# A change to a kernel

A Trainium2 kernel in raw Bass. Each change is traced through the code before it is run; then its result is given, and at the end why.

## The inputs

The reference program's inputs, by name, type and shape:

~~~text
L0_attn_a_x: float32 [2, 1024, 128]
L0_attn_a_ln1_w: float32 [128]
L0_attn_a_ln2_w: float32 [128]
L0_attn_a_w_in: float32 [256, 128]
L0_attn_a_w_gate: float32 [256, 128]
L0_attn_a_a_param: float32 [256]
L0_attn_a_w_a: float32 [256, 256]
L0_attn_a_w_out: float32 [128, 256]
L0_attn_a_w_mlp_gate: float32 [512, 128]
L0_attn_a_w_mlp_up: float32 [512, 128]
L0_attn_a_w_mlp_down: float32 [128, 512]
L0_attn_b_Wq: float32 [128, 128]
L0_attn_b_Wk: float32 [128, 128]
L0_attn_b_Wv: float32 [128, 128]
L0_attn_b_rel_bias_table: float32 [511, 16]
L0_attn_b_ln_gamma: float32 [128]
L0_attn_b_ln_beta: float32 [128]
L0_ffn_wi: float32 [512, 128]
L0_ffn_bi: float32 [512]
L0_ffn_wo: float32 [128, 512]
L0_ffn_bo: float32 [128]
L0_ffn_lora_A: float32 [8, 16, 128]
L0_ffn_lora_B: float32 [8, 512, 16]
L0_ffn_gate_w: float32 [8, 128]
L0_ffn_gate_b: float32 [8]
~~~

## The kernel

This version passes the check below. Parts that the changes do not touch are left out, as marked.

~~~python
import numpy as np
import concourse.bass as bass
from concourse import mybir
from contextlib import ExitStack
FP32 = mybir.dt.float32
BF16 = mybir.dt.bfloat16
ALU = mybir.AluOpType
ACT = mybir.ActivationFunctionType
AXX = mybir.AxisListType.X
P = 128
NB = 2
S = 1024
NT = S // P
HALF = S // 2
TH = NT // 2
BLOCKS = [(b, h) for b in range(NB) for h in range(2)]
REC = 2
FC = 4
NE, RANK = 8, 16
UW = P + NE
NH, HD = 16, 8
GH = 4
GW = GH * HD
NG = NH // GH
GROUPS = NB * NG
BUFS = 3
NPART = 3
STACK = NPART * NPART * HD
DEPTH = STACK + NPART
VW = 32
BIASW = 512
LAST = 510
LN_EPS, RMS_EPS = 1e-5, 1e-6
SCALE = float(P) ** -0.5
UNDERFLOW = -87.336544
N_CONSTS = 5 + NE
ONE_PAIR = float(np.array([0x3F803F80], np.uint32).view(np.float32)[0])
N_REC, N_MLP, N_FFN0, N_ATTN, N_OUT, N_FFN1 = range(6)
# ... lines 39 to 61 stand in the diff
        jobs += [(f"Trec.{b}.{h}", "act") for h in range(2)]
        for kind in ("XI", "G", "A"):
            for x, y in ((0, 0), (0, 1), (1, 0), (1, 1)):
                h, c = (y, x) if kind == "A" else (x, y)
                jobs.append((f"{kind}.{b}.{h}.{c}", "act"))
# ... lines 67 to 71 left out
    for q in range(len(BLOCKS) + 2):
        if q < 4:
            b, h = BLOCKS[q]
            for c in range(FC):
                jobs += [(f"MG.{b}.{h}.{c}", "dve"), (f"MU.{b}.{h}.{c}", "dve")]
        if 1 <= q < 5:
# ... lines 78 to 107 stand in the diff
MAXES = GH * NT
FIRST = 2
EARLY = 10
NEXT_MAXES = [("max", 1, k) for k in range(EARLY, MAXES)]
AFTER_NEXT = [("max", 2, 0), ("turn", 1, 0)] + [("max", 2, k) for k in range(1, EARLY)]
# ... lines 113 to 118 stand in the diff
LOGITS_STEP, ROUTE_STEP = 11, 13
def ring_of(left):
    return (RING_LAST, RING_BEFORE_LAST, RING)[min(left, 2)]
def ring_needs(items, k):
    kind, d, _ = items[k]
    made_from = {"turn": ("max", d, MAXES - 1), "bias_turn": ("bias", d, 0)}.get(kind)
    return max(k - 1, items.index(made_from) + 1 if made_from in items else 0)
def build(nc, x_in, out, w, tab):
    ctx = ExitStack()
    with ctx:
        def sb(name, shape, dt=FP32):
            return ctx.enter_context(nc.sbuf_tensor(name, shape, dt))
        def sem(name):
            return ctx.enter_context(nc.semaphore(name))
# ... lines 133 to 144 left out
        woT = sb("woT", [P, FC, P])
# ... lines 146 to 150 left out
        wqkvT = sb("wqkvT", [P, 3, P])
# ... lines 152 to 155 left out
        ones = sb("ones", [P, P])
        rank_of = sb("rank_of", [P, NE])
        one_pair = sb("one_pair", [P, 1])
        neghalf = sb("neghalf", [P, 2 * TH])
# ... lines 160 to 166 left out
        v_all = x1[:].rearrange("p b t c -> p (b t c)").rearrange("p (g t c) -> p g t c", g=GROUPS, t=NT)
# ... lines 168 to 170 left out
        veps = sb("veps", [P, NB, 2, 2 * TH])
        rstd = sb("rstd", [P, NB, 2, 2 * TH])
        msq = sb("msq", [P, NB, NT])
        hT = sb("hT", [P, NB, S])
        oT = sb("oT", [P, NB, S])
        DENSE = 11 * S
        TAIL = 8 * S
        arena = sb("arena", [P, NB * DENSE + TAIL])
        def carve(start, *shapes):
            tiles_ = []
            for shape in shapes:
                size = 1
                for n in shape:
                    size *= n
                flat = arena[:, start:start + size]
                axes = " ".join(f"a{i}" for i in range(len(shape)))
                tiles_.append(flat.rearrange(f"p ({axes}) -> p {axes}", **{f"a{i}": n for i, n in enumerate(shape)}) if len(shape) > 1 else flat)
                start += size
            return tiles_
        rec, mlp, moe = [], [], []
# ... lines 191 to 203 stand in the diff
                                                     ("lg", "ls", "ls2", "ex", "key", "pick0", "pick1", "pickd"))
        m1, m2, k1, k2, esum, ersum, e2, val = (sb(n, [P, NB, NT]) for n in ("m1", "m2", "k1", "k2", "esum", "ersum", "e2", "val"))
        cs = sb("cs", [P, NB, P])
        negmax = sb("negmax", [P, BUFS, GH * NT])
        nm_rest = sb("nm_rest", [GH * NT, P])
# ... lines 209 to 213 left out
        banks = ctx.enter_context(nc.psum_tensor("banks", [P, 8, HALF], FP32))
        def slot_of(n):
            return banks[:, 2 * (n % 2):2 * (n % 2) + 2, :]
        def score_bank(g, n):
            return banks[:, 4 + (g * STEPS * GH + n) % 3, :]
        pv_bank = banks[:, 7, :]
        w_small = sem("w_small")
        w_rec, w_mlp, w_ffn, w_att, bo2_ready, k_ones = (sem(n) for n in ("w_rec", "w_mlp", "w_ffn", "w_att", "bo2_ready", "k_ones"))
# ... lines 222 to 224 left out
        filled, act_emptied, dve_emptied = sem("filled"), sem("act_emptied"), sem("dve_emptied")
        stats_ready, rstd_ready, norm_ready = sem("stats_ready"), sem("rstd_ready"), sem("norm_ready")
        one_minus_sq, root_ready, y_ready, gate_sig = sem("one_minus_sq"), sem("root_ready"), sem("y_ready"), sem("gate_sig")
        logits_ready, exps_ready, second_ready, exp2_ready = (sem(n) for n in ("logits_ready", "exps_ready", "second_ready", "exp2_ready"))
        h_ready = sem("h_ready")
        qk_high, qk_mid, qk_low = sem("qk_high"), sem("qk_mid"), sem("qk_low")
        qk_stored = [sem(f"qk_stored{b}") for b in range(NB)]
        products_loaded = [[sem(f"products_loaded{n}{h}") for h in range(GH)] for n in range(BUFS)]
        bias_loaded, varying_ready, v_ready = sem("bias_loaded"), sem("varying_ready"), sem("v_ready")
        ring_filled, ring_emptied, negmax_split = sem("ring_filled"), sem("ring_emptied"), sem("negmax_split")
        negmax_loaded = sem("negmax_loaded")
        scores_filled, exp_done, pv_done, pv_out = sem("scores_filled"), sem("exp_done"), sem("pv_done"), sem("pv_out")
# ... lines 237 to 246 left out
        def emptied(name):
            engine, k = EMPTYING[name]
            return (act_emptied if engine == "act" else dve_emptied), k
# ... lines 250 to 255 left out
        def _(sp):
# ... lines 257 to 265 left out
            for dst, src in ((wqkvT[:], rows_of(w["wqkvT"])), (gamma[:], w["gamma"].broadcast_to([P, P])),
                             (beta[:], w["beta"].broadcast_to([P, P])), (t_last[:], w["t_last"].broadcast_to([P, GROUPS * GH]))):
                sp.dma_start(dst, src).then_inc(w_att, 16)
            def store_parts(b):
                for k in range(4):
# ... lines 271 to 277 stand in the diff
                    head = bass.ds(G * GW + h * HD, HD)
                    for i in range(NPART):
                        rows = slice(i * NPART * HD, (i + 1) * NPART * HD)
                        sp.dma_start(qs[rows, buf, h, :], scratch[0, i, head, :].unsqueeze(0).broadcast_to([NPART, HD, S])).then_inc(products_loaded[buf][h], 16)
# ... lines 282 to 317 left out
        def _(pool):
            pool.dma_start(x0[:, 1], x_tiles(x_in, 1)).then_inc(x_loaded[1], 16)
            pool.memset(ident[:], 0.0).then_inc(zeroed, 1)
            pool.memset(neghalf[:], -0.5).then_inc(consts, 1)
            pool.memset(ones[:], 1.0).then_inc(consts, 1)
# ... lines 323 to 328 left out
                               pattern=[[-1, P]], channel_multiplier=1).then_inc(consts, 1)
            pool.wait_ge(consts, N_CONSTS)
# ... lines 331 to 337 stand in the diff
                pool.wait_ge(rstd_ready, 2 * NORM_AT[N_REC, b] + 2)
                for t in range(NT):
                    last = pool.tensor_scalar(z[:, b, t, :], x0[:, b, t, :], mv[:, b, t, 0:1], rstd[:, b, t // TH, t % TH:t % TH + 1],
                                              ALU.subtract, ALU.mult)
                last.then_inc(z_ready, 1)
# ... lines 343 to 345 left out
            def v_copy(G, buf):
                pool.tensor_copy(vpg[:, buf, :, :, 0:HD], v_all[:, bass.ds(G, 1), :, :].rearrange("p o t (h d) -> p (o t) h d", d=HD)).then_inc(v_ready, 1)
            pool.wait_ge(*emptied("R0.1.1"))
            pool.memset(vpg, 0.0).then_inc(zeroed, 1)
# ... lines 350 to 379 left out
        def _(act):
            for dst, src in ((ln1_w[:], w["ln1_w"]), (a_param[:], w["a_param"]), (ln2_w[:], w["ln2_w"]), (bi[:], w["bi"]), (bo[:], w["bo"])):
                act.dma_start(dst, src).then_inc(w_small, 16)
            def take(name, dst, func=ACT.Identity, signal=None, **kw):
                act.wait_ge(filled, INDEX[name] + 1)
                act.activation(dst, banks[:, BANK[name], :], func, **kw).then_inc(signal or act_emptied, 1)
            def half(tile, h):
                return tile[:, h * HALF:(h + 1) * HALF]
            def ffn(f):
# ... lines 389 to 398 stand in the diff
                for h in range(2):
                    take(f"T{f}.{b}.{h}", half(hT[:, b], h))
            def route(f, b):
                act.wait_ge(logits_ready, NB * f + b + 1)
                act.activation(ex[:, b], ls[:, b], ACT.Exp).then_inc(exps_ready, 1)
                act.wait_ge(second_ready, NB * f + b + 1)
                act.activation(e2[:, b], m2[:, b], ACT.Exp).then_inc(exp2_ready, 1)
            def expand(f, q):
                b, h = BLOCKS[q]
                h0, _, _, _, umT = moe[b]
                for k in range(2):
                    take(f"X{f}.{b}.{h}.{k}", half(umT[:, k, :], h))
                for c in range(FC):
# ... lines 412 to 417 stand in the diff
            for b in range(NB):
                xinT, gT, aT, sT, _ = rec[b]
                for h in range(2):
                    take(f"Trec.{b}.{h}", half(hT[:, b], h), scale=ln1_w[:])
# ... lines 422 to 437 left out
            for q in range(len(BLOCKS) + 1):
                if q < 4:
                    b, h = BLOCKS[q]
                    sg = mlp[b][0]
                    for c in range(FC):
                        k = h * FC + c
                        if k >= 2:
                            act.wait_ge(*emptied(f"MG.{b}.{(k - 2) // FC}.{(k - 2) % FC}"))
                        take(f"MG.{b}.{h}.{c}", sg[:, k % 2, :], ACT.Sigmoid, signal=gate_sig)
                if q >= 1:
                    b, h = BLOCKS[q - 1]
                    take(f"MD.{b}.{h}", half(oT[:, b], h))
            act.wait_ge(bo2_ready, 1)
# ... lines 451 to 469 stand in the diff
            def step(G, g, s):
                if s >= 2 or not (isinstance(G, int) and G == 0):
                    act.wait_ge(pv_done, at(G, pv_done, s - 1))
# ... lines 473 to 479 stand in the diff
                        act.wait_ge(ring_filled, at(G, ring_filled, 0))
                        take_pv(G, 0)
# ... lines 482 to 500 left out
        def _(dve):
            def bank(name, width=HALF):
# ... lines 503 to 511 left out
            def stats_half(n, b, src, h):
                for t in range(h * TH, (h + 1) * TH):
                    dve.bn_stats(stats[:, b, t, :], tile_of(src, b, t))
                dve.drain()
                for t in range(h * TH, (h + 1) * TH):
                    dve.bn_aggr(mv[:, b, t, :], stats[:, b, t, :])
                dve.drain()
                mean, var = mv[:, b, tiles(h), 0], mv[:, b, tiles(h), 1]
                if n == N_MLP:
                    dve.tensor_tensor(msq[:, b, tiles(h)], mean, mean, ALU.mult)
                    dve.drain()
                    dve.scalar_tensor_tensor(out=veps[:, b, h, 0:TH], in0=var, scalar=RMS_EPS, in1=msq[:, b, tiles(h)],
                                             op0=ALU.add, op1=ALU.add).then_inc(stats_ready, 1)
                elif n == N_REC:
                    dve.tensor_scalar(veps[:, b, h, TH:2 * TH], var, 1.0 + RMS_EPS, RMS_EPS * LN_EPS, ALU.mult, ALU.add)
                    dve.drain()
                    dve.tensor_scalar(veps[:, b, h, 0:TH], var, LN_EPS, None, ALU.add).then_inc(stats_ready, 1)
                else:
                    dve.tensor_scalar(veps[:, b, h, 0:TH], var, LN_EPS, None, ALU.add).then_inc(stats_ready, 1)
            def normed_half(n, b, src, h):
                dve.wait_ge(rstd_ready, 2 * NORM_AT[n, b] + h + 1)
                for t in range(h * TH, (h + 1) * TH):
                    r = rstd[:, b, h, TH + t % TH:TH + t % TH + 1] if n == N_REC else rstd[:, b, h, t % TH:t % TH + 1]
                    dst = tile_of(nt, b, t) if src is not o_tok else nt[:, b, t, :].rearrange("p (g c) -> p g c", g=NG)
                    if n == N_MLP:
                        last = dve.tensor_scalar(dst, tile_of(src, b, t), r, None, ALU.mult)
                    else:
                        last = dve.tensor_scalar(dst, tile_of(src, b, t), mv[:, b, t, 0:1], r, ALU.subtract, ALU.mult)
                if n != N_OUT:
                    last.then_inc(norm_ready, 1)
            def norm(n, b, src):
                dve.drain()
                for h in range(2):
                    stats_half(n, b, src, h)
                for h in range(2):
                    normed_half(n, b, src, h)
# ... lines 548 to 559 left out
            def route(f, b):
# ... lines 561 to 580 left out
                um = moe[b][3]
                for j in range(NT // 2):
                    u = bank(f"U{f}.{b}.{j}", 2 * UW).rearrange("p (t c) -> p t c", c=UW)[:, :, 0:P].rearrange("p t (e r) -> p t e r", r=RANK)
                    for k, pick in enumerate((pick0, pickd)):
                        last = dve.tensor_tensor(um[:, k, 2 * j:2 * j + 2, :].rearrange("p t (e r) -> p t e r", r=RANK), u,
# ... lines 586 to 594 left out
            def sums(f, q):
                b, h = BLOCKS[q]
                h0, h1, hs, _, _ = moe[b]
                for c in range(FC):
                    name = f"HB{f}.{b}.{h}.{c}"
                    wait_filled(name)
                    dve.tensor_scalar(h1[:, c % 2, :], bank(name), bi[:, c:c + 1], 0.0, ALU.add, ALU.max).then_inc(dve_emptied, 1)
                    dve.wait_ge(*emptied(name))
                    dve.tensor_tensor(hs[:, c, h * HALF:(h + 1) * HALF], h1[:, c % 2, :], h0[:, c, :], ALU.add).then_inc(h_ready, 1)
            def add_ffn(f, q):
                b, h = BLOCKS[q]
                name = f"R{f}.{b}.{h}"
                wait_filled(name)
                for t in range(h * TH, (h + 1) * TH):
# ... lines 609 to 624 stand in the diff
                norm(N_REC, b, x0)
            dve.wait_ge(w_small, 16 * 5)
            dve.tensor_scalar(bo2[:], bo[:], 2.0, None, ALU.mult).then_inc(bo2_ready, 1)
            for b in range(NB):
                xinT, gT, aT, sT, yT = rec[b]
                for c in range(REC):
                    dve.wait_ge(*emptied(f"A.{b}.1.{c}"))
                    dve.tensor_tensor(sT[:, c, :], aT[:, c, :], aT[:, c, :], ALU.mult)
                    dve.drain()
                    dve.tensor_scalar(sT[:, c, :], sT[:, c, :], -1.0, 1.0, ALU.mult, ALU.add).then_inc(one_minus_sq, 1)
# ... lines 635 to 653 left out
            for q in range(len(BLOCKS) + 2):
                if q < 4:
                    b, h = BLOCKS[q]
                    sg, sgu, m_T = mlp[b]
                    for c in range(FC):
                        k = h * FC + c
                        dve.wait_ge(gate_sig, q * FC + c + 1)
                        dve.tensor_tensor(sgu[:, k % 2, :], sg[:, k % 2, :], bank(f"MG.{b}.{h}.{c}"), ALU.mult).then_inc(dve_emptied, 1)
                        wait_filled(f"MU.{b}.{h}.{c}")
                        dve.wait_ge(*emptied(f"MG.{b}.{h}.{c}"))
                        dve.tensor_tensor(m_T[:, c, h * HALF:(h + 1) * HALF], sgu[:, k % 2, :], bank(f"MU.{b}.{h}.{c}"), ALU.mult).then_inc(dve_emptied, 1)
                if q >= 2:
                    b, h = BLOCKS[q - 2]
                    wait_filled(f"Rmlp.{b}.{h}")
                    dve.tensor_tensor(x[:, b, tiles(h), :], x[:, b, tiles(h), :], bank(f"Rmlp.{b}.{h}").rearrange("p (t d) -> p t d", d=P), ALU.add).then_inc(dve_emptied, 1)
# ... lines 669 to 699 stand in the diff
                rows = slot[0:GH * NT, 0, 0:P]
                dve.tensor_copy(nm_part[:, 0, :], rows)
                dve.drain()
                dve.tensor_tensor(nm_rest[:], rows, nm_part[:, 0, :], ALU.subtract).then_inc(ring_emptied, 1)
                dve.drain()
                dve.tensor_copy(nm_part[:, 1, :], nm_rest[:])
                dve.drain()
                dve.tensor_tensor(nm_part[:, 2, :], nm_rest[:], nm_part[:, 1, :], ALU.subtract).then_inc(negmax_split, 1)
            def empty(G, g, item, slot):
                kind, d, k = item
                if kind == "max":
                    max_item(slot, (g + d) % BUFS, k).then_inc(ring_emptied, 1)
                elif kind == "turn":
                    split_negmax(slot)
                elif kind == "bias":
                    dve.tensor_copy(biasT, slot[:, 0, :]).then_inc(ring_emptied, 1)
                elif kind == "bias_turn":
                    dve.tensor_copy(bias_tok[:], slot[:, 0, :].rearrange("p (t g v) -> p t g v", g=GH, v=VW)[:, :, :, 0:HD]).then_inc(ring_emptied, 1)
                else:
                    o = slot.rearrange("p a (t g v) -> p (a t) g v", g=GH, v=VW)
                    dst = o_tok[:, bass.ds(G, 1), :, :].rearrange("p o t (g d) -> p (o t) g d", d=HD)
                    dve.reciprocal(rl[:], o[:, :, :, HD])
                    dve.drain()
                    dve.tensor_tensor(dst, o[:, :, :, 0:HD], rl[:].unsqueeze(3).broadcast_to([P, NT, GH, HD]), ALU.mult).then_inc(ring_emptied, 1)
# ... lines 724 to 732 stand in the diff
                    empty(G, g, item, ring_slot(k))
            def attended_out(b):
# ... lines 735 to 740 stand in the diff
                    dve.tensor_tensor(nt[:, b], nt[:, b], tile[:].unsqueeze(1).broadcast_to([P, NT, P]), op)
                dve.drain()
                dve.tensor_tensor(x[:, b], x[:, b], nt[:, b], ALU.add)
                norm(N_FFN1, b, x)
            with dve.Fori(0, (GROUPS - 2) // BUFS) as i:
                for n in range(BUFS):
                    round_items(i * BUFS + n, n, RING)
            round_items(GROUPS - 2, GROUPS - 2, RING_BEFORE_LAST)
            round_items(GROUPS - 1, GROUPS - 1, RING_LAST[:2])
            attended_out(0)
            attended(0)
# ... lines 752 to 758 stand in the diff
                if BEFORE[name]:
                    pe.wait_ge(*emptied(BEFORE[name]))
            def dense(name, terms):
                begin(name)
                for i, (lhsT, rhs) in enumerate(terms):
                    last = pe.matmul(banks[:, BANK[name], :], lhsT, rhs, start=i == 0, stop=i == len(terms) - 1)
                last.then_inc(filled, 1)
            def flip(name, blocks):
                begin(name)
                for i, src in enumerate(blocks):
                    last = pe.transpose(banks[:, BANK[name], i * P:(i + 1) * P], src, ident[:])
                last.then_inc(filled, 1)
            def half(tile, h):
                return tile[:, h * HALF:(h + 1) * HALF]
            def chunk(tile, c):
                return tile[:, c * P:(c + 1) * P]
            def flip_norm(n, b, prefix):
                for h in range(2):
                    pe.wait_ge(norm_ready, 2 * FLIPPED_AT[n, b] + h + 1)
                    flip(f"{prefix}.{b}.{h}", [nt[:, b, h * TH + i, :] for i in range(TH)])
            def back(src_job, job, b, h):
                pe.wait_ge(*emptied(f"{src_job}.{b}.{h}"))
                flip(f"{job}.{b}.{h}", [chunk(oT[:, b], h * TH + i) for i in range(TH)])
            def logits(f, b):
                for j in range(NT // 2):
                    name = f"U{f}.{b}.{j}"
                    pe.wait_ge(*emptied(f"T{f}.{b}.{j // 2}"))
                    begin(name)
# ... lines 787 to 799 stand in the diff
                            pe.wait_ge(*emptied(f"U{f}.{b}.3"))
                        if f == 1 and q == 1:
                            pe.wait_ge(ring_emptied, at(GROUPS - 1, ring_emptied, len(RING_LAST)))
                        for k in range(2):
                            flip(f"X{f}.{b}.{h}.{k}", [moe[b][3][:, k, h * TH + i, :] for i in range(TH)])
                        base(b, h, 0)
                        base(b, h, 1)
                        pe.wait_ge(*emptied(f"X{f}.{b}.{h}.1"))
                        for c in range(FC):
# ... lines 809 to 826 stand in the diff
                flip_norm(N_REC, b, "Trec")
                pe.wait_ge(w_rec, 16 * 4)
                for h in range(2):
                    pe.wait_ge(*emptied(f"Trec.{b}.{h}"))
# ... lines 831 to 835 left out
                for c in range(REC):
                    for h in range(2):
                        pe.wait_ge(*emptied(f"XI.{b}.{h}.1"))
# ... lines 839 to 848 left out
            for q in range(len(BLOCKS) + 2):
                if q < 4:
                    b, h = BLOCKS[q]
                    pe.wait_ge(*emptied(f"Tmlp.{b}.{h}"))
# ... lines 853 to 855 left out
                if 1 <= q < 5:
                    b, h = BLOCKS[q - 1]
                    pe.wait_ge(*emptied(f"MU.{b}.{h}.{FC - 1}"))
                    dense(f"MD.{b}.{h}", [(mdT[:, c, :], half(mlp[b][2][:, c, :], h)) for c in range(FC)])
                if q >= 2:
                    back("MD", "Rmlp", *BLOCKS[q - 2])
            pe.wait_ge(w_ffn, 16 * 5)
# ... lines 863 to 888 stand in the diff
                if t == 0:
                    pe.wait_ge(products_loaded[buf][h], (G + d - buf) * (16 * 2 * NPART // BUFS) + 16 * 2 * NPART)
                for half_ in range(2):
                    last = pe.matmul(slot[:, half_, :], qs[0:STACK, buf, h, t * P:(t + 1) * P], ks[0:STACK, buf, h, half_ * HALF:(half_ + 1) * HALF],
# ... lines 893 to 896 left out
            def bias_part(G, g, slot):
                pe.wait_ge(varying_ready, at(G, varying_ready, 1))
                for t in range(NT - 1, TH - 1, -1):
                    skip = (NT - 1 - t) * P
                    for h in range(GH):
                        last = pe.matmul(slot[32 * h:32 * h + VW, 0, 0:BIASW - skip], vpg[:, g % BUFS, t, h, :], varying[:, h, skip:BIASW],
                                         start=t == NT - 1, stop=t == TH)
                return last
            def turn_bias(slot):
                for t in range(TH):
                    last = pe.transpose(slot[:, 0, t * P:(t + 1) * P], chunk(biasT, t), ident[:])
                return last
            def turn_out(G, slot):
                pe.wait_ge(pv_out, at(G, pv_out, 2))
                for t in range(NT):
                    last = pe.transpose(slot[:, t // TH, (t % TH) * P:(t % TH + 1) * P], chunk(pvT, t), ident[:])
                return last
            def fill(G, g, item, slot):
                kind, d, k = item
                if kind == "max":
                    last = max_item(G, g, slot, d, k)
                elif kind == "turn":
                    last = turn_maxes(g, slot, d)
                elif kind == "bias":
                    last = bias_part(G, g, slot)
                elif kind == "bias_turn":
                    last = turn_bias(slot)
                else:
                    last = turn_out(G, slot)
                last.then_inc(ring_filled, 1)
            def fill_ahead(k):
                if ring_needs(RING_AHEAD, k) > 0:
                    pe.wait_ge(ring_emptied, ring_needs(RING_AHEAD, k))
                fill(-1, -1, RING_AHEAD[k], slot_of(k))
# ... lines 931 to 933 left out
            def scores(G, g, s, h):
                n = s * GH + h
                if n == 0:
                    pe.wait_ge(negmax_loaded, at(G, negmax_loaded, 16 * NPART))
                if n >= 3 or not (isinstance(G, int) and G == 0):
                    pe.wait_ge(exp_done, at(G, exp_done, n - 2))
# ... lines 940 to 942 left out
            def weigh(G, g, s):
                t, q = s % NT, s // NT
                pe.wait_ge(exp_done, at(G, exp_done, (s + 1) * GH))
                if t == 0:
                    if q == 0:
                        pe.wait_ge(v_ready, at(G, v_ready, 1))
# ... lines 949 to 955 stand in the diff
                scores(G, g, s, 0)
                if len(ring) > 0:
# ... lines 958 to 969 left out
            def beside(items, j):
                share = RING[j * len(RING) // STEPS:(j + 1) * len(RING) // STEPS]
                return [items.index(x) for x in share if x in items]
            def round_(G, g, items):
                def fill_item(k):
                    fill_round(G, g, items, k)
# ... lines 976 to 983 stand in the diff
                step(0, 0, s, fill_ahead, list(range(start, start + share)))
            with pe.Fori(0, (GROUPS - 2) // BUFS) as i:
                for n in range(BUFS):
                    round_(i * BUFS + n, n, RING)
# ... lines 988 to 1032 left out
~~~

## The check

Each version is built for the chip and then run in the instruction-level simulator with its race detector on. The run must end, and the outputs must be finite and agree with the reference within bounds. A version can fail by a data race, a semaphore race, a deadlock, NaN or inf, wrong values, a read of memory that it has not written, or a refusal by the build. The simulator fills memory that was never written with NaN and refuses most reads of bytes that still belong to an earlier tile. The race detector takes semaphore waits and drains, with what follows from them, as order. Queue order serves between TensorE's matmuls and transposes, except in the row-tile case below; on another engine it does not order a compute instruction's write after an earlier compute instruction's read, whatever the distance. It also counts as data races, when nothing orders them, two engines on one PSUM bank and 32-partition quadrant, reads included; two matmuls from different row tiles of one tiling mode into one bank and quadrant; and two Pool instructions in which different Q7 cores both read or both write the same 16 partitions, the cores being counted from each operand's start partition. A wait on an engine's compute instruction covers its earlier compute instructions. Most reads of SBUF or PSUM bytes last written under another tensor's name are refused, padding included.

## Change 1, to the kernel above

~~~diff
--- before.py
+++ after.py
@@ -39,23 +39,32 @@
 NORMS = [(n, b) for n in range(4) for b in range(NB)] + [(n, b) for b in range(NB) for n in (N_OUT, N_FFN1)]
 NORM_AT = {nb: i for i, nb in enumerate(NORMS)}
 FLIPPED_AT = {nb: i for i, nb in enumerate(x for x in NORMS if x[0] != N_OUT)}
+ROW1_AFTER = (0, 1)
+QK_BESIDE = 3
 def ffn_order(f):
     def logits(b):
         return [(f"T{f}.{b}.{h}", "act") for h in range(2)] + [(f"U{f}.{b}.{j}", "dve") for j in range(4)]
     jobs = logits(0)
-    for q in range(len(BLOCKS) + 2):
+    for q in range(len(BLOCKS) + 1):
         if q < 4:
             b, h = BLOCKS[q]
             jobs += [(f"X{f}.{b}.{h}.{k}", "act") for k in range(2)]
             jobs += [(f"HA{f}.{b}.{h}.{c}", "act") for c in range(FC)]
+        if f == 0 and q == QK_BESIDE:
+            jobs += q_and_k(0)
+        if q >= 1:
+            jobs.append(("O%d.%d.%d" % (f, *BLOCKS[q - 1]), "act"))
+        if q < 4:
             jobs += [(f"HB{f}.{b}.{h}.{c}", "dve") for c in range(FC)]
-        if 1 <= q < 5:
-            jobs.append(("O%d.%d.%d" % (f, *BLOCKS[q - 1]), "act"))
-        if q == 1:
+        if q >= 1:
+            jobs.append(("R%d.%d.%d" % (f, *BLOCKS[q - 1]), "dve"))
+        if q == ROW1_AFTER[f]:
             jobs += logits(1)
-        if q >= 2:
-            jobs.append(("R%d.%d.%d" % (f, *BLOCKS[q - 2]), "dve"))
     return jobs
+def q_and_k(b):
+    return [(f"Tatt.{b}.{h}", "act") for h in range(2)] + [(f"QK.{b}.{w}.{h}", "dve") for w in range(2) for h in range(2)]
+def values(b):
+    return [(f"V.{b}.{h}", "dve") for h in range(2)] + [(f"CS.{b}", "dve")]
 def dense_order():
     jobs = []
     for b in range(NB):
@@ -78,30 +87,32 @@
             jobs.append(("MD.%d.%d" % BLOCKS[q - 1], "act"))
         if q >= 2:
             jobs.append(("Rmlp.%d.%d" % BLOCKS[q - 2], "dve"))
-    jobs += ffn_order(0)
-    for b in range(NB):
-        jobs += [(f"Tatt.{b}.{h}", "act") for h in range(2)]
-        jobs += [(f"QK.{b}.{w}.{h}", "dve") for w in range(2) for h in range(2)]
-    for b in range(NB):
-        jobs += [(f"V.{b}.{h}", "dve") for h in range(2)]
-        jobs.append((f"CS.{b}", "dve"))
-    return jobs + ffn_order(1)
+    return jobs + ffn_order(0) + values(0) + q_and_k(1) + values(1) + ffn_order(1)
 def assign_banks(order):
-    bank, turn, turns = {}, 0, list(range(8))
+    bank, held, turn, turns = {}, set(), 0, list(range(8))
     for name, _ in order:
+        if name == FIRST_BESIDE_RING:
+            turn, turns = 0, [4, 5, 6, 7]
         if name in IN_LAST_GROUP:
             bank[name] = IN_LAST_GROUP[name]
             turn, turns = 0, [0, 1, 4, 5, 6, 7, 2, 3]
         elif name.startswith("HB"):
             bank[name] = bank["HA" + name[2:]]
+            held.discard(bank[name])
         else:
-            bank[name] = turns[turn % 8]
+            while turns[turn % len(turns)] in held:
+                turn += 1
+            bank[name] = turns[turn % len(turns)]
             turn += 1
+            if name.startswith("HA"):
+                held.add(bank[name])
     return bank
+FIRST_BESIDE_RING = "Tatt.1.0"
 IN_LAST_GROUP = {"T1.0.0": 0, "T1.0.1": 1, "U1.0.0": 2, "U1.0.1": 3, "U1.0.2": 0, "U1.0.3": 1}
 JOBS = dense_order()
 BANK = assign_banks(JOBS)
 INDEX = {name: i for i, (name, _) in enumerate(JOBS)}
+LAST_IN_RING = [[n for n, _ in JOBS[:INDEX[FIRST_BESIDE_RING]] if BANK[n] == k][-1] for k in range(4)]
 EMPTYING = {name: (c, sum(x[1] == c for x in JOBS[: i + 1])) for i, (name, c) in enumerate(JOBS)}
 BEFORE = {name: ([None] + [n for n, _ in JOBS[:i] if BANK[n] == BANK[name]])[-1] for i, (name, _) in enumerate(JOBS)}
 STEPS = 2 * NT
@@ -113,6 +124,7 @@
 RING = NEXT_MAXES[:4] + [("bias", 0, 0), NEXT_MAXES[4], ("bias_turn", 0, 0)] + NEXT_MAXES[5:] + AFTER_NEXT + [("out", 0, 0)]
 RING_AHEAD = [("max", 1, k) for k in range(MAXES)] + AFTER_NEXT
 BESIDE_FIRST = EARLY - 1
+RING_BEFORE = {"Tatt": 6, "QK": 12, "V": 16}
 BIAS_AT = RING.index(("bias", 0, 0))
 RING_BEFORE_LAST = [item for item in RING if item[1] < 2]
 RING_LAST = [item for item in RING if item[1] < 1]
@@ -191,13 +203,16 @@
         for b in range(NB):
             rec.append(carve(b * DENSE, *[[REC, S]] * 5))
             mlp.append(carve(b * DENSE, [2, HALF], [2, HALF], [FC, S]))
-            moe.append(carve(b * DENSE, [FC, HALF], [2, HALF], [FC, S], [2, NT, P], [2, S]))
-        q_words, pvT, biasT, vpg, qk_rest, qk_words = carve(
-            0, [BUFS * GH * S // 2], [S], [BIASW], [BUFS, NT, GH, VW], [NB, 2, S], [NB * 2 * NPART * S // 2])
-        probs = qk_rest.rearrange("p b w t -> p (b w t)").rearrange("p (n h t) -> p n h t", n=2, h=GH)
-        varying = qk_words[:, 0:GH * BIASW].rearrange("p (h c) -> p h c", h=GH)
+            um, *others, umT = carve(b * DENSE, [2, NT, P], [FC, HALF], [2, HALF], [FC, S], [2, S])
+            moe.append([*others, um, umT])
+        remains, part_words = [2, S], [2 * NPART * S // 2]
+        q_words, rest_0, words_0 = carve(0, [BUFS * GH * S // 2], remains, part_words)
+        rest_1, words_1, pvT, biasT, vpg = carve(DENSE, remains, part_words, [S], [BIASW], [BUFS, NT, GH, VW])
+        qk_rest = (rest_0, rest_1)
+        qk_part = [m.bitcast(BF16).rearrange("p (w n t) -> p w n t", w=2, n=NPART) for m in (words_0, words_1)]
+        probs = [m.rearrange("p w t -> p (w t)").rearrange("p (h t) -> p h t", h=GH) for m in qk_rest]
+        varying = words_1[:, 0:GH * BIASW].rearrange("p (h c) -> p h c", h=GH)
         qs = q_words.bitcast(BF16).rearrange("p (n h t) -> p n h t", n=BUFS, h=GH)
-        qk_part = qk_words.bitcast(BF16).rearrange("p (b w n t) -> p b w n t", b=NB, w=2, n=NPART)
         k_words, bias_raw = carve(NB * DENSE, [BUFS * GH * S // 2], [GH, BIASW])
         ks = k_words.bitcast(BF16).rearrange("p (n h t) -> p n h t", n=BUFS, h=GH)
         lg, ls, ls2, ex, key, pick0, pick1, pickd = (sb(n, [P, NB, NT, NE]) for n in
@@ -271,7 +286,7 @@
                     which, h = k // 2, k % 2
                     sp.wait_ge(qk_low, 4 * b + k + 1)
                     sp.dma_start(scratch[which, :, b * P:(b + 1) * P, h * HALF:(h + 1) * HALF].rearrange("n p t -> p n t"),
-                                 qk_part[:, b, which, :, h * HALF:(h + 1) * HALF]).then_inc(qk_stored[b], 16)
+                                 qk_part[b][:, which, :, h * HALF:(h + 1) * HALF]).then_inc(qk_stored[b], 16)
                 sp.wait_ge(qk_stored[b], 64)
             def load_products(G, buf):
                 for h in range(GH):
@@ -331,7 +346,8 @@
             def rstds(n, b):
                 for h in range(2):
                     pool.wait_ge(stats_ready, 2 * NORM_AT[n, b] + h + 1)
-                    pool.tensor_tensor(rstd[:, b, h, :], veps[:, b, h, :], neghalf[:], ALU.pow).then_inc(rstd_ready, 1)
+                    width = 2 * TH if n == N_REC else TH
+                    pool.tensor_tensor(rstd[:, b, h, 0:width], veps[:, b, h, 0:width], neghalf[:, 0:width], ALU.pow).then_inc(rstd_ready, 1)
             for b in range(NB):
                 rstds(N_REC, b)
             for b in range(NB):
@@ -389,10 +405,12 @@
                 for q in range(len(BLOCKS) + 1):
                     if q < 4:
                         expand(f, q)
+                    if f == 0 and q == QK_BESIDE:
+                        q_and_k(0)
                     if q >= 1:
                         b, h = BLOCKS[q - 1]
                         take(f"O{f}.{b}.{h}", half(oT[:, b], h), bias=bo2[:])
-                    if q == 1:
+                    if q == ROW1_AFTER[f]:
                         turn_norm(f, 1)
                         route(f, 1)
             def turn_norm(f, b):
@@ -412,6 +430,19 @@
                     if h:
                         act.wait_ge(h_ready, (f * len(BLOCKS) + q - 1) * FC + c + 1)
                     take(f"HA{f}.{b}.{h}.{c}", h0[:, c, :], ACT.Relu, bias=bi[:, c:c + 1])
+            def part_of(b, k, i):
+                return half(qk_part[b][:, k // 2, i, :], k % 2)
+            def mid(b, k):
+                act.wait_ge(*emptied(f"QK.{b}.{k // 2}.{k % 2}"))
+                act.activation(part_of(b, k, 1), half(qk_rest[b][:, k // 2, :], k % 2), ACT.Copy).then_inc(qk_mid, 1)
+            def q_and_k(b):
+                for h in range(2):
+                    take(f"Tatt.{b}.{h}", half(hT[:, b], h))
+                for k in range(4):
+                    take(f"QK.{b}.{k // 2}.{k % 2}", part_of(b, k, 0), ACT.Copy, signal=qk_high)
+                    if k:
+                        mid(b, k - 1)
+                mid(b, 3)
             act.wait_ge(consts, N_CONSTS)
             act.activation(k_words[64:96], one_pair[64:96].broadcast_to([32, BUFS * GH * S // 2]), ACT.Copy).then_inc(k_ones, 1)
             act.wait_ge(w_small, 16 * 5)
@@ -451,19 +482,7 @@
             turn_norm(0, 0)
             route(0, 0)
             ffn(0)
-            def part_of(b, k, i):
-                return half(qk_part[:, b, k // 2, i, :], k % 2)
-            def mid(b, k):
-                act.wait_ge(*emptied(f"QK.{b}.{k // 2}.{k % 2}"))
-                act.activation(part_of(b, k, 1), half(qk_rest[:, b, k // 2, :], k % 2), ACT.Copy).then_inc(qk_mid, 1)
-            for b in range(NB):
-                for h in range(2):
-                    take(f"Tatt.{b}.{h}", half(hT[:, b], h))
-                for k in range(4):
-                    take(f"QK.{b}.{k // 2}.{k % 2}", part_of(b, k, 0), ACT.Copy, signal=qk_high)
-                    if k:
-                        mid(b, k - 1)
-                mid(b, 3)
+            q_and_k(1)
             def take_pv(G, q):
                 act.wait_ge(pv_done, at(G, pv_done, NT * (q + 1)))
                 act.activation(half(pvT, q), pv_bank, ACT.Copy).then_inc(pv_out, 1)
@@ -473,7 +492,7 @@
                 for h in range(GH):
                     n = s * GH + h
                     act.wait_ge(scores_filled, at(G, scores_filled, n + 1))
-                    act.activation(probs[:, s % 2, h, :], score_bank(g, n), ACT.Exp, scale=SCALE).then_inc(exp_done, 1)
+                    act.activation(probs[s % 2][:, h, :], score_bank(g, n), ACT.Exp, scale=SCALE).then_inc(exp_done, 1)
                     if h == GH - 2 and s == 0 and not (isinstance(G, int) and G == 0):
                         take_pv(G - 1, 1)
                     if h == GH - 2 and s == NT:
@@ -609,16 +628,16 @@
                     last = dve.scalar_tensor_tensor(out=x[:, b, t, :], in0=bank(name)[:, (t % TH) * P:(t % TH + 1) * P], scalar=val[:, b, t:t + 1],
                                                     in1=x[:, b, t, :], op0=ALU.mult, op1=ALU.add)
                 last.then_inc(dve_emptied, 1)
-            def ffn(f, after):
-                for q in range(len(BLOCKS) + 2):
+            def ffn(f, beside):
+                for q in range(len(BLOCKS) + 1):
+                    if q in beside:
+                        beside[q]()
                     if q < 4:
                         sums(f, q)
-                    if q in after:
-                        after[q]()
-                    if q == 1:
+                    if q >= 1:
+                        add_ffn(f, q - 1)
+                    if q == ROW1_AFTER[f]:
                         route(f, 1)
-                    if q >= 2:
-                        add_ffn(f, q - 2)
             dve.memset(zero_t[:], 0.0)
             for b in range(NB):
                 dve.wait_ge(x_loaded[b], 16)
@@ -669,31 +688,33 @@
                     if h:
                         norm(N_FFN0, b, x)
             route(0, 0)
-            ffn(0, {})
-            for b in range(NB):
-                norm(N_ATTN, b, x)
             def part_of(b, k, i):
-                return qk_part[:, b, k // 2, i, (k % 2) * HALF:(k % 2 + 1) * HALF]
+                return qk_part[b][:, k // 2, i, (k % 2) * HALF:(k % 2 + 1) * HALF]
             def rest_of(b, k):
-                return qk_rest[:, b, k // 2, (k % 2) * HALF:(k % 2 + 1) * HALF]
+                return qk_rest[b][:, k // 2, (k % 2) * HALF:(k % 2 + 1) * HALF]
             def low(b, k):
                 dve.wait_ge(qk_mid, 4 * b + k + 1)
                 dve.tensor_tensor(part_of(b, k, 2), rest_of(b, k), part_of(b, k, 1), ALU.subtract).then_inc(qk_low, 1)
-            for b in range(NB):
+            def parts(b):
                 for k in range(4):
                     dve.wait_ge(qk_high, 4 * b + k + 1)
                     dve.tensor_tensor(rest_of(b, k), bank(f"QK.{b}.{k // 2}.{k % 2}"), part_of(b, k, 0), ALU.subtract).then_inc(dve_emptied, 1)
                     if k:
                         low(b, k - 1)
                 low(b, 3)
-            dve.wait_ge(w_att, 16 * 4)
-            for b in range(NB):
+            def values(b):
                 for h in range(2):
                     wait_filled(f"V.{b}.{h}")
                     dve.tensor_copy(v_all[:, b * NG:(b + 1) * NG, tiles(h), :], bank(f"V.{b}.{h}").rearrange("p (t g c) -> p g t c", g=NG, c=GW)).then_inc(dve_emptied, 1)
                 wait_filled(f"CS.{b}")
                 dve.tensor_tensor(cs[:, b].rearrange("p (h d) -> p h d", d=HD), bank(f"CS.{b}", P).rearrange("p (h d) -> p h d", d=HD),
                                   t_last[:, b * NH:(b + 1) * NH].unsqueeze(2).broadcast_to([P, NH, HD]), ALU.mult).then_inc(dve_emptied, 1)
+            def row_0():
+                norm(N_ATTN, 0, x)
+                parts(0)
+            ffn(0, {QK_BESIDE: row_0})
+            dve.wait_ge(w_att, 16 * 4)
+            values(0)
             def max_item(slot, buf, k):
                 return dve.tensor_reduce(negmax[:, buf, k:k + 1], slot.rearrange("p a b -> p (a b)"), axis=AXX, op=ALU.max, negate=True)
             def split_negmax(slot):
@@ -724,9 +745,21 @@
                     dve.drain()
                     dve.tensor_tensor(dst[:, 0:TH], dst[:, 0:TH], bias_tok[:], ALU.add)
                     dve.drain()
-            for k, item in enumerate(RING_AHEAD):
-                dve.wait_ge(ring_filled, k + 1)
-                empty(None, -1, item, slot_of(k))
+            def empty_ahead(start, stop):
+                for k in range(start, stop):
+                    dve.wait_ge(ring_filled, k + 1)
+                    empty(None, -1, RING_AHEAD[k], slot_of(k))
+            dve.drain()
+            for h in range(2):
+                stats_half(N_ATTN, 1, x, h)
+            empty_ahead(0, RING_BEFORE["Tatt"] - 2)
+            for h in range(2):
+                normed_half(N_ATTN, 1, x, h)
+            empty_ahead(RING_BEFORE["Tatt"] - 2, RING_BEFORE["QK"])
+            parts(1)
+            empty_ahead(RING_BEFORE["QK"], RING_BEFORE["V"])
+            values(1)
+            empty_ahead(RING_BEFORE["V"], len(RING_AHEAD))
             def round_items(G, g, items, first=0):
                 for k, item in enumerate(items, first):
                     dve.wait_ge(ring_filled, at(G, ring_filled, k + 1))
@@ -735,6 +768,8 @@
                 o = o_tok[:, b * NG:(b + 1) * NG, :, :]
                 dve.tensor_tensor(o, o, cs[:, b].rearrange("p (g c) -> p g c", g=NG).unsqueeze(2).broadcast_to([P, NG, NT, GW]), ALU.add)
                 norm(N_OUT, b, o_tok)
+            def finish_row_1():
+                attended(1)
             def attended(b):
                 for op, tile in ((ALU.mult, gamma), (ALU.add, beta)):
                     dve.drain()
@@ -752,7 +787,7 @@
             route(1, 0)
             round_items(GROUPS - 1, GROUPS - 1, RING_LAST[2:], 2)
             attended_out(1)
-            ffn(1, {0: lambda: attended(1)})
+            ffn(1, {1: finish_row_1})
         @block.tensor
         def _(pe):
             def begin(name):
@@ -787,13 +822,30 @@
                     for i in range(2):
                         last = pe.matmul(banks[:, BANK[name], i * UW:(i + 1) * UW], chunk(hT[:, b], 2 * j + i), agT[:], start=True, stop=True)
                     last.then_inc(filled, 1)
+            def keys_and_queries(b):
+                for which in range(2):
+                    for h in range(2):
+                        pe.wait_ge(*emptied(f"Tatt.{b}.{h}"))
+                        dense(f"QK.{b}.{which}.{h}", [(wqkvT[:, which, :], half(hT[:, b], h))])
+            def values(b):
+                for h in range(2):
+                    name = f"V.{b}.{h}"
+                    begin(name)
+                    for i in range(TH):
+                        last = pe.matmul(banks[:, BANK[name], i * P:(i + 1) * P], chunk(hT[:, b], h * TH + i), wqkvT[:, 2, :], start=True, stop=True)
+                    last.then_inc(filled, 1)
+                begin(f"CS.{b}")
+                pe.wait_ge(*emptied(f"V.{b}.1"))
+                for t in range(NT):
+                    last = pe.matmul(banks[:, BANK[f"CS.{b}"], 0:P], ones[:], v_all[:, b * NG:(b + 1) * NG, t, :], start=t == 0, stop=t == NT - 1)
+                last.then_inc(filled, 1)
             def ffn(f):
                 def base(b, h, c):
                     begin(f"HA{f}.{b}.{h}.{c}")
                     pe.matmul(banks[:, BANK[f"HA{f}.{b}.{h}.{c}"], :], chunk(wiT, c), half(hT[:, b], h), start=True, stop=False, skip_group_check=True)
                 def lora(name, b, h, c, k):
                     pe.matmul(banks[:, BANK[name], :], chunk(bT, c), half(moe[b][4][:, k, :], h), start=False, stop=k == 1, skip_group_check=True).then_inc(filled, 1)
-                for q in range(len(BLOCKS) + 2):
+                for q in range(len(BLOCKS) + 1):
                     if q < 4:
                         b, h = BLOCKS[q]
                         if h == 0:
@@ -809,18 +861,24 @@
                             if c >= 2:
                                 base(b, h, c)
                             lora(f"HA{f}.{b}.{h}.{c}", b, h, c, 0)
+                    if f == 0 and q == QK_BESIDE:
+                        pe.wait_ge(w_att, 16 * 4)
+                        flip_norm(N_ATTN, 0, "Tatt")
+                        keys_and_queries(0)
+                    if q >= 1:
+                        b, h = BLOCKS[q - 1]
+                        pe.wait_ge(h_ready, (f * len(BLOCKS) + q) * FC)
+                        dense(f"O{f}.{b}.{h}", [(woT[:, c, :], half(moe[b][2][:, c, :], h)) for c in range(FC)])
+                    if q < 4:
+                        b, h = BLOCKS[q]
                         for c in range(FC):
                             pe.wait_ge(*emptied(f"HA{f}.{b}.{h}.{c}"))
                             lora(f"HB{f}.{b}.{h}.{c}", b, h, c, 1)
-                    if 1 <= q < 5:
-                        b, h = BLOCKS[q - 1]
-                        pe.wait_ge(h_ready, (f * len(BLOCKS) + q) * FC)
-                        dense(f"O{f}.{b}.{h}", [(woT[:, c, :], half(moe[b][2][:, c, :], h)) for c in range(FC)])
-                    if q == 1:
+                    if q >= 1:
+                        back(f"O{f}", f"R{f}", *BLOCKS[q - 1])
+                    if q == ROW1_AFTER[f]:
                         flip_norm((N_FFN0, N_FFN1)[f], 1, f"T{f}")
                         logits(f, 1)
-                    if q >= 2:
-                        back(f"O{f}", f"R{f}", *BLOCKS[q - 2])
             pe.wait_ge(consts, N_CONSTS)
             for b in range(NB):
                 xinT = rec[b][0]
@@ -863,26 +921,7 @@
             flip_norm(N_FFN0, 0, "T0")
             logits(0, 0)
             ffn(0)
-            pe.wait_ge(w_att, 16 * 4)
-            for b in range(NB):
-                flip_norm(N_ATTN, b, "Tatt")
-                for which in range(2):
-                    for h in range(2):
-                        pe.wait_ge(*emptied(f"Tatt.{b}.{h}"))
-                        dense(f"QK.{b}.{which}.{h}", [(wqkvT[:, which, :], half(hT[:, b], h))])
-            for b in range(NB):
-                for h in range(2):
-                    name = f"V.{b}.{h}"
-                    begin(name)
-                    for i in range(TH):
-                        last = pe.matmul(banks[:, BANK[name], i * P:(i + 1) * P], chunk(hT[:, b], h * TH + i), wqkvT[:, 2, :], start=True, stop=True)
-                    last.then_inc(filled, 1)
-                begin(f"CS.{b}")
-                pe.wait_ge(*emptied(f"V.{b}.1"))
-                for t in range(NT):
-                    last = pe.matmul(banks[:, BANK[f"CS.{b}"], 0:P], ones[:], v_all[:, b * NG:(b + 1) * NG, t, :], start=t == 0, stop=t == NT - 1)
-                last.then_inc(filled, 1)
-            pe.wait_ge(*emptied("CS.1"))
+            values(0)
             def max_item(G, g, slot, d, k):
                 buf = (g + d) % BUFS
                 h, t = k // NT, k % NT
@@ -949,7 +988,7 @@
                     if q or not (isinstance(G, int) and G == 0):
                         pe.wait_ge(pv_out, at(G, pv_out, q))
                 for h in range(GH):
-                    last = pe.matmul(pv_bank[32 * h:32 * h + VW, :], vpg[:, g % BUFS, t, h, :], probs[:, s % 2, h, :],
+                    last = pe.matmul(pv_bank[32 * h:32 * h + VW, :], vpg[:, g % BUFS, t, h, :], probs[s % 2][:, h, :],
                                      start=t == 0, stop=t == NT - 1)
                 last.then_inc(pv_done, 1)
             def step(G, g, s, fill_item, ring):
@@ -976,8 +1015,20 @@
                 for j in range(STEPS):
                     s = FIRST + j
                     step(G + s // STEPS, g + s // STEPS, s % STEPS, fill_item, beside(items, j))
-            for k in range(len(RING_AHEAD) - BESIDE_FIRST):
+            for name in LAST_IN_RING:
+                pe.wait_ge(*emptied(name))
+            for k in range(RING_BEFORE["Tatt"]):
                 fill_ahead(k)
+            flip_norm(N_ATTN, 1, "Tatt")
+            for k in range(RING_BEFORE["Tatt"], RING_BEFORE["QK"]):
+                fill_ahead(k)
+            keys_and_queries(1)
+            for k in range(RING_BEFORE["QK"], RING_BEFORE["V"]):
+                fill_ahead(k)
+            values(1)
+            for k in range(RING_BEFORE["V"], len(RING_AHEAD) - BESIDE_FIRST):
+                fill_ahead(k)
+            pe.wait_ge(*emptied("CS.1"))
             for s in range(FIRST):
                 share = BESIDE_FIRST // FIRST + s * (BESIDE_FIRST % FIRST)
                 start = len(RING_AHEAD) - (BESIDE_FIRST if s == 0 else share)
~~~

### Trace

Step 1. The diff, hunk by hunk.
- Job order: one q less. `O` moves before `HB`, `R` follows in the same q, and `logits(1)` comes after q=0 (f=0) or q=1 (f=1). `q_and_k(0)` enters at q=3 of f=0; `values(0)`, `q_and_k(1)`, `values(1)` follow.
- `assign_banks`: banks held from HA to HB; from `Tatt.1.0` on, banks 4 to 7. New `LAST_IN_RING`, `RING_BEFORE`.
- Arena: `um` first in `moe`; remainders and parts split per row; `probs` a list; `varying` in `words_1`.
- SP: parts indexing. Pool: rstd width.
- ACT, DVE, PE: row-0 Q/K inside `ffn(0)`, row-1 work among `RING_AHEAD` items, `attended(1)` at q=1.

Step 2. Arena sizes. S=1024, DENSE=11264. `moe`: um 0..2048, h0 ..4096, h1 ..5120, hs ..9216, umT ..11264, exact. Region 0: q_words 0..6144, rest_0 ..8192, words_0 ..11264, exact. Region 1: rest_1 0..2048, words_1 ..5120, pvT ..6144, biasT ..6656, vpg ..9728. Everything fits and the arena itself has not grown. The part view is 3072 words = 6144 bf16 = 2·3·1024. Each `probs` is 2048 = 4·512, one HALF per head.

Step 3. Do row-0 parts, written at q=3, overwrite live data? rest_0 and words_0 cover hs[0] from 6144 and all of umT[0]. hs[0] is last read by `O0.0.1` at q=2, umT[0] by `HB0.0.1.*` at q=1. ACT writes `part_of` after `filled` for a QK job, issued later by PE, so those reads are complete. DVE writes `rest_of` after `qk_high`, which carries the same order. h1[0] is at 4096..5120, outside both.

Step 4. Is x row 0 complete for `norm(N_ATTN, 0, x)`? DVE's q=2 trip runs `add_ffn(f, 1)`, block (0,1); `row_0` starts q=3 and `norm` opens with a drain. Yes. `norm_ready` then counts FFN0 0, FFN0 1, ATTN 0, ATTN 1, as `FLIPPED_AT` does.

Step 5. Counts at q=3. PE fills X, HA, Tatt, QK, O, HB, R; the jobs list has exactly that. DVE increments 4 QK, 4 HB, 1 R, again in list order. ACT takes X, HA, Tatt, then O, while QK uses `qk_high`, and QK is labelled dve. After the loop both sides have V.0, CS.0, then QK.1, V.1, CS.1. For q=0, f=0: R is absent, T0.1 and U0.1 follow HB on PE, and ACT and DVE agree.

Step 6. Can q=3 lock? ACT's HA waits `h_ready` 9..12, given by DVE at q=2. PE's `O0.1.0` waits 12, also given. DVE sits in `parts(0)` needing QK fills, which PE issues before HB, and `qk_mid`, which ACT issues before O. Four HA banks are held and four rotate; each rotating bank is emptied by a job preceding HB in both orders. No cycle among the printed waits.

Step 7. HB accumulates onto HA with `start=False`. Could another job's start clear those bits? `held` skips the bank until its HB is assigned, so O, Tatt and QK cannot land there. For f=1, q=0 gives X 0,1 and HA 4..7; q=1 gives X 2,3, HA 0,1,4,5, O 6, R 7. Banks 2 and 3 retain the `ring_emptied` wait.

Step 8. Ring and row 1. Slots use banks 0..3; Tatt.1 is 4,5, QK.1 6,7,4,5, V.1 6,7, CS.1 4. Before ring item 0, PE waits on every name in `LAST_IN_RING`. For early items `fill_ahead(k)` needs k-1: item 5 needs 4, and DVE empties items 0..3 before the normalisation. PE then flips Tatt. DVE empties 4..11, PE fills 6..11, then QK; 12..15, then V. The turns lie beyond item 31, so no negmax dependence appears early. The two orders mesh. PE waits `emptied("CS.1")` before scores and weighing reuse banks 4..7; DVE's count covers QK and V, and bank chaining covers Tatt.

Step 9. Early maxes need `products_loaded`. Groups 0 and 1 are row-0 heads, so their data need only `store_parts(0)`. If SP stored row 1 before loading them, PE would wait for loads and SP for row 1's `qk_low`. SP's main sequence is left out, so this is unresolved; per-row `qk_stored` semaphores and a per-row function fit the harmless order.

Step 10. Pool: `row_0` needs `rstds(N_ATTN, 0)` before R0.1.1 is emptied, while Pool waits `emptied("R0.1.1")` before the vpg memset. Had rstds stood after that wait, there would be a cycle. Three lines ahead of it are left out and may hold those calls; no printed line places them later.

Step 11. vpg memset overwrites hs[1] and umT[1] words 6656..9728. Both are read by PE jobs at or before `O0.1.1`, which precedes R0.1.1. Ordered, and disjoint from rest_1 and words_1.

Step 12. Row-1 parts overwrite um[1], h0[1], h1[1]. DVE's last h0 read is in `sums(0, 3)`; ACT's first part write follows Tatt.1, which needed `norm_ready` given by DVE after that. `varying` formerly lay in row 0's part words and is now in row 1's. Its writer's wait is left out; a wait on only row 0's store would be a race. Nothing printed shows that.

Step 13. probs[0] lies in rest_0, probs[1] in rest_1. DVE's last reads, `low(b, 3)`, precede later ring empties and `emptied("CS.1")`, on which PE waits before scores; ACT then waits `scores_filled`. Its own old mid reads are covered through `qk_mid`.

Step 14. um[0] for f=1 is written during group 7, over q buffer 0. Group 7 uses buffer 1; buffer 0 last served group 6. DVE has already emptied round 6's `out`, filled after `pv_out` at(6, 2), hence after all group-6 scores. There is no group 9 to reload it. h0[0] over buffer 1 is written only after HA1 fills, past the last scores. um[1], over probs[1], comes after `U1.1.*` fills at the end of q=1.

Step 15. rstd width: non-REC norms read only `rstd[..., 0:TH]`; REC still computes 8 columns. `attended(1)` at q=1 precedes `flip_norm` of T1.1 on PE, and `h_ready` 20 for `O1.0.0` comes from DVE's q=0. The trip proceeds.

Step 16. Weighing. No printed line yields a failure. What remains rests on unseen lines: SP's load order and Pool's rstd position (deadlock), and the `varying` writer's wait (race). The riskiest new access is um[0] over `qs` in the last group, closed by the emptied `out` of group 6. A pass is expected.

Verdict before the run: it passes the check (chance of passing: 72 in 100).

### Result

The version passed the check.

## Why change 1 passed

A near version failed with a data race:

~~~text
RaceCondition: Single-core race (core 0)
WRITE(arena) without proper synchronization with prior op READ(arena) which is PE instruction #290, but this WRITE is only synchronized with PE instructions through #286.
Prior Instruction I-4476 :  PE Matmult out=[dt.float32@banks_set+3072:[[4096, 128], [1, 512]]] in=[dt.float32@arena_set+15360:[[30720, 128], [1, 512]], dt.float32@woT_set+128:[[512, 128], [1, 128]]] start_tensor_calc=False stop_tensor_calc=False tile_size=(128, 128) tile_position=(0, 0) 
[cut]
~~~

From that version to this one (the hunks that bear on the fault; 6 others are left out):

~~~diff
--- before.py
+++ after.py
@@ -199,11 +204,14 @@
             rec.append(carve(b * DENSE, *[[REC, S]] * 5))
             mlp.append(carve(b * DENSE, [2, HALF], [2, HALF], [FC, S]))
-            moe.append(carve(b * DENSE, [FC, HALF], [2, HALF], [FC, S], [2, NT, P], [2, S]))
-        q_words, pvT, biasT, vpg, qk_rest, qk_words = carve(
-            0, [BUFS * GH * S // 2], [S], [BIASW], [BUFS, NT, GH, VW], [NB, 2, S], [NB * 2 * NPART * S // 2])
-        probs = qk_rest.rearrange("p b w t -> p (b w t)").rearrange("p (n h t) -> p n h t", n=2, h=GH)
-        varying = qk_words[:, 0:GH * BIASW].rearrange("p (h c) -> p h c", h=GH)
+            um, *others, umT = carve(b * DENSE, [2, NT, P], [FC, HALF], [2, HALF], [FC, S], [2, S])
+            moe.append([*others, um, umT])
+        remains, part_words = [2, S], [2 * NPART * S // 2]
+        q_words, rest_0, words_0 = carve(0, [BUFS * GH * S // 2], remains, part_words)
+        rest_1, words_1, pvT, biasT, vpg = carve(DENSE, remains, part_words, [S], [BIASW], [BUFS, NT, GH, VW])
+        qk_rest = (rest_0, rest_1)
+        qk_part = [m.bitcast(BF16).rearrange("p (w n t) -> p w n t", w=2, n=NPART) for m in (words_0, words_1)]
+        probs = [m.rearrange("p w t -> p (w t)").rearrange("p (h t) -> p h t", h=GH) for m in qk_rest]
+        varying = words_1[:, 0:GH * BIASW].rearrange("p (h c) -> p h c", h=GH)
         qs = q_words.bitcast(BF16).rearrange("p (n h t) -> p n h t", n=BUFS, h=GH)
-        qk_part = qk_words.bitcast(BF16).rearrange("p (b w n t) -> p b w n t", b=NB, w=2, n=NPART)
         k_words, bias_raw = carve(NB * DENSE, [BUFS * GH * S // 2], [GH, BIASW])
         ks = k_words.bitcast(BF16).rearrange("p (n h t) -> p n h t", n=BUFS, h=GH)
@@ -424,8 +432,8 @@
                     take(f"HA{f}.{b}.{h}.{c}", h0[:, c, :], ACT.Relu, bias=bi[:, c:c + 1])
             def part_of(b, k, i):
-                return half(qk_part[:, b, k // 2, i, :], k % 2)
+                return half(qk_part[b][:, k // 2, i, :], k % 2)
             def mid(b, k):
                 act.wait_ge(*emptied(f"QK.{b}.{k // 2}.{k % 2}"))
-                act.activation(part_of(b, k, 1), half(qk_rest[:, b, k // 2, :], k % 2), ACT.Copy).then_inc(qk_mid, 1)
+                act.activation(part_of(b, k, 1), half(qk_rest[b][:, k // 2, :], k % 2), ACT.Copy).then_inc(qk_mid, 1)
             def q_and_k(b):
                 for h in range(2):
~~~

The tight place is q=3 of `ffn(0)`. There row 0's Q/K parts are written before PE has finished row 1's feed-forward. PE issues `keys_and_queries(0)` first and then `O0.1.0`, which reads `hs[1]`. A wait on a QK `filled` therefore covers nothing about that read.

The near version had the same order but the old arena. Its `qk_words` began at 6144+1024+512+3072+4096 = 14848, so row 0's parts took 14848..17920. Its `hs[1]` began at 11264+2048+1024 = 14336.

The message's read, `arena_set+15360` with `woT_set+128`, is the c=1 term of `O0.1.0`. The message does not name the writer. It is likely ACT's `mid(0, 0)`, whose `part_of(0, 0, 1)` starts at 14848+512 = 15360 and which follows only the first two QK products.

In this version `q_words, rest_0, words_0 = carve(0, ...)` puts row 0's parts at 8192..11264, and `hs[1]` is at 16384..20480. Row 0's remainders, at 6144..8192, also stay inside row 0's region. What the parts and remainders together cover there, `hs[0]` from 6144 and `umT[0]`, was last read by `O0.0.1` and `HB0.0.1.*`, issued before the QK products.

In the kernel before the change all of `ffn(0)` preceded the QK products. The deciding rule is the check's: a wait covers an engine's instructions only up to the awaited one.

On a chip. No chip run of this version is shown, and a pass in the simulator leaves that open.

The trace in hindsight. The forecast was right. Steps 2 and 3 decide it: the recounted regions are right, and the row 0 bytes under the parts were read before the QK products. Step 3 asked only about row 0's data. It never said that `O0.1.0` is issued after those products and reads `hs[1]`, so the near fault is closed only by step 2's disjoint sums. Step 16 instead ranked `um[0]` over `qs` as riskiest.



Steps 9, 10 and 12 rested on left-out lines. The pass settles, for the simulator, SP's load order, Pool's rstd order and the wait before `varying`.

To carry over. When work for one row is moved between another row's jobs, compare the bytes it writes with every operand that the interleaved engine reads after the awaited instruction, the other row's buffers included.
